# Startup loads of biases, gate weights and expert weights: where they are issued, which semaphore counts them and where the kernel waits

A Trainium2 kernel in raw Bass, reviewed for correctness before it was run.

## The reference

~~~python
import numpy as np
import jax
import jax.numpy as jnp
def _softmax(x, axis=-1):
    return jax.nn.softmax(x, axis=axis)
def _gelu(x):
    return jax.nn.gelu(x, approximate=True)
def _silu(x):
    return jax.nn.silu(x)
def _sigmoid(x):
    return jax.nn.sigmoid(x)
def _layernorm(x, axis=-1, eps=1e-05):
    m = jnp.mean(x, axis=axis, keepdims=True)
    v = jnp.var(x, axis=axis, keepdims=True)
    return (x - m) / jnp.sqrt(v + eps)
def _scatter_add(tgt, idx, src, axis=0):
    return tgt.at[idx].add(src)
def _segment_sum(src, seg, n):
    return jax.ops.segment_sum(src, seg, n)
kernel_name = 'mk_seq_preln_d2_jaxref_r8_e19150'
def setup_inputs(seed: int=0):
    np.random.seed(seed)
    _w = jnp.asarray
    def _L0_attn_setup():
        import jax, jax.numpy as jnp
        import numpy as np
        D_MODEL = 128
        N_HEADS = 16
        D_HEAD = D_MODEL // N_HEADS
        key = jax.random.key(seed)
        k1, k2, k3 = jax.random.split(key, 3)
        x = jax.random.normal(k1, (4, 256, D_MODEL), dtype=jnp.float32)
        s = 1.0 / np.sqrt(D_MODEL)
        W_qkv = jax.random.uniform(k2, (3 * D_MODEL, D_MODEL), dtype=jnp.float32, minval=-s, maxval=s)
        W_out = jax.random.uniform(k3, (D_MODEL, D_MODEL), dtype=jnp.float32, minval=-s, maxval=s)
        return {'x': x, 'W_qkv': W_qkv, 'W_out': W_out}
    _L0_attn_in = _L0_attn_setup()
    def _L0_ffn_setup():
        import jax, jax.numpy as jnp
        import numpy as np
        B, N, D = (4, 256, 128)
        SPARSITY = 0.01
        key = jax.random.key(seed)
        k1, k2, k3 = jax.random.split(key, 3)
        x = jax.random.normal(k1, (B, N, D), dtype=jnp.float32)
        spatial = jax.random.normal(k2, (D, D), dtype=jnp.float32) * 0.02
        freq = jnp.fft.fft(spatial, axis=-1)
        k = int(D * SPARSITY)
        mag = jnp.abs(freq)
        kth = jax.lax.top_k(mag, k)[0][:, -1:]
        w_sparse = jnp.where(mag >= kth, freq, 0.0 + 0j)
        bias = jax.random.normal(k3, (D,), dtype=jnp.float32) * 0.01
        return {'x': x, 'w_freq_real': jnp.real(w_sparse).astype(jnp.float32), 'w_freq_imag': jnp.imag(w_sparse).astype(jnp.float32), 'bias': bias}
    _L0_ffn_in = _L0_ffn_setup()
    def _L1_attn_setup():
        import jax, jax.numpy as jnp
        import numpy as np
        B, T, EMB, HEADS = (4, 256, 128, 16)
        CHUNK = EMB // HEADS
        key = jax.random.key(seed)
        kx, kq, kk, kv, ku = jax.random.split(key, 5)
        s = CHUNK ** (-0.5)
        return {'x': jax.random.normal(kx, (B, T, EMB), jnp.float32), 'Wq': jax.random.normal(kq, (CHUNK, CHUNK), jnp.float32) * s, 'Wk': jax.random.normal(kk, (CHUNK, CHUNK), jnp.float32) * s, 'Wv': jax.random.normal(kv, (CHUNK, CHUNK), jnp.float32) * s, 'Wu': jax.random.normal(ku, (EMB, EMB), jnp.float32) * EMB ** (-0.5), 'bu': jnp.zeros((EMB,), jnp.float32)}
    _L1_attn_in = _L1_attn_setup()
    def _L1_ffn_setup():
        import jax, jax.numpy as jnp
        import numpy as np
        B, S, D = (2, 128, 128)
        E, H, K, G = (8, 256, 2, 32)
        key = jax.random.key(seed)
        ks = jax.random.split(key, 5)
        return {'x': jax.random.normal(ks[0], (B, S, D), jnp.float32), 'wg1': jax.random.normal(ks[1], (D, G), jnp.float32) * 0.02, 'bg1': jnp.zeros((G,), jnp.float32), 'wg2': jax.random.normal(ks[2], (G, E), jnp.float32) * 0.02, 'w_in': jax.random.uniform(ks[3], (E, D, H), jnp.float32, -1.0 / D, 1.0 / D), 'w_out': jax.random.uniform(ks[4], (E, H, D), jnp.float32, -1.0 / H, 1.0 / H)}
    _L1_ffn_in = _L1_ffn_setup()
    _d = {'L0_attn_x': _L0_attn_in['x'], 'L0_attn_W_qkv': _L0_attn_in['W_qkv'], 'L0_attn_W_out': _L0_attn_in['W_out'], 'L0_ffn_w_freq_real': _L0_ffn_in['w_freq_real'], 'L0_ffn_w_freq_imag': _L0_ffn_in['w_freq_imag'], 'L0_ffn_bias': _L0_ffn_in['bias'], 'L1_attn_Wq': _L1_attn_in['Wq'], 'L1_attn_Wk': _L1_attn_in['Wk'], 'L1_attn_Wv': _L1_attn_in['Wv'], 'L1_attn_Wu': _L1_attn_in['Wu'], 'L1_attn_bu': _L1_attn_in['bu'], 'L1_ffn_wg1': _L1_ffn_in['wg1'], 'L1_ffn_bg1': _L1_ffn_in['bg1'], 'L1_ffn_wg2': _L1_ffn_in['wg2'], 'L1_ffn_w_in': _L1_ffn_in['w_in'], 'L1_ffn_w_out': _L1_ffn_in['w_out']}
    _x0 = _d['L0_attn_x']
    _d['L0_attn_x'] = jax.random.normal(jax.random.fold_in(jax.random.key(seed), 1), (4, 1024, 128), dtype=_x0.dtype)
    del _x0
    return _d
def reference(L0_attn_x, L0_attn_W_qkv, L0_attn_W_out, L0_ffn_w_freq_real, L0_ffn_w_freq_imag, L0_ffn_bias, L1_attn_Wq, L1_attn_Wk, L1_attn_Wv, L1_attn_Wu, L1_attn_bu, L1_ffn_wg1, L1_ffn_bg1, L1_ffn_wg2, L1_ffn_w_in, L1_ffn_w_out):
    def _L0_attn_ref(x, W_qkv, W_out):
        import jax, jax.numpy as jnp
        import numpy as np
        D_MODEL = 128
        N_HEADS = 16
        D_HEAD = D_MODEL // N_HEADS
        B, T, C = x.shape
        qkv = jnp.einsum('btc,oc->bto', x, W_qkv)
        q, k, v = jnp.split(qkv, 3, axis=-1)
        def split_heads(t):
            return t.reshape(B, T, N_HEADS, D_HEAD).transpose(0, 2, 1, 3)
        q, k, v = (split_heads(q), split_heads(k), split_heads(v))
        scale = D_HEAD ** (-0.5)
        scores = jnp.einsum('bhqd,bhkd->bhqk', q, k) * scale
        mask = jnp.triu(jnp.ones((T, T), dtype=bool), k=1)
        scores = jnp.where(mask, -jnp.inf, scores)
        att = jax.nn.softmax(scores, axis=-1)
        out = jnp.einsum('bhqk,bhkd->bhqd', att, v)
        out = out.transpose(0, 2, 1, 3).reshape(B, T, C)
        return jnp.einsum('btc,oc->bto', out, W_out)
    def _L0_ffn_ref(x, w_freq_real, w_freq_imag, bias):
        import jax, jax.numpy as jnp
        import numpy as np
        B, N, D = (4, 256, 128)
        SPARSITY = 0.01
        w = jax.lax.complex(w_freq_real, w_freq_imag)
        x_freq = jnp.fft.fft(x, axis=-1)
        y_freq = jnp.einsum('bnd,do->bno', x_freq, w)
        y = jnp.real(jnp.fft.ifft(y_freq, axis=-1))
        return y + bias
    def _L1_attn_ref(x, Wq, Wk, Wv, Wu, bu):
        import jax, jax.numpy as jnp
        import numpy as np
        B, T, EMB, HEADS = (4, 256, 128, 16)
        CHUNK = EMB // HEADS
        b, t, d = x.shape
        h = HEADS
        c = d // h
        xh = x.reshape(b, t, h, c)
        scale = d ** (-0.25)
        q = jnp.einsum('bthc,oc->btho', xh, Wq) * scale
        k = jnp.einsum('bthc,oc->btho', xh, Wk) * scale
        v = jnp.einsum('bthc,oc->btho', xh, Wv)
        scores = jnp.einsum('bihc,bjhc->bhij', q, k)
        i = jnp.arange(t)[:, None]
        j = jnp.arange(t)[None, :]
        scores = jnp.where(j > i, -jnp.inf, scores)
        attn = jax.nn.softmax(scores, axis=-1)
        y = jnp.einsum('bhij,bjhc->bihc', attn, v).reshape(b, t, d)
        return y @ Wu.T + bu
    def _L1_ffn_ref(x, wg1, bg1, wg2, w_in, w_out):
        import jax, jax.numpy as jnp
        import numpy as np
        B, S, D = (2, 128, 128)
        E, H, K, G = (8, 256, 2, 32)
        b, s, d = x.shape
        xt = x.reshape(-1, d)
        n = xt.shape[0]
        g = jax.nn.gelu(xt @ wg1 + bg1, approximate=False)
        logits = g @ wg2
        probs = jax.nn.softmax(logits, axis=-1)
        top_vals, top_idx = jax.lax.top_k(probs, K)
        gates = jnp.zeros_like(probs).at[jnp.arange(n)[:, None], top_idx].set(top_vals)
        h = jax.nn.gelu(jnp.einsum('nd,edh->enh', xt, w_in), approximate=False)
        o = jnp.einsum('enh,ehd->end', h, w_out)
        y = jnp.einsum('ne,end->nd', gates, o)
        return y.reshape(b, s, d)
    x = L0_attn_x
    x = x + _L0_attn_ref(_layernorm(x, axis=-1), L0_attn_W_qkv, L0_attn_W_out)
    x = x + _L0_ffn_ref(_layernorm(x, axis=-1), L0_ffn_w_freq_real, L0_ffn_w_freq_imag, L0_ffn_bias)
    x = x + _L1_attn_ref(_layernorm(x, axis=-1), L1_attn_Wq, L1_attn_Wk, L1_attn_Wv, L1_attn_Wu, L1_attn_bu)
    x = x + _L1_ffn_ref(_layernorm(x, axis=-1), L1_ffn_wg1, L1_ffn_bg1, L1_ffn_wg2, L1_ffn_w_in, L1_ffn_w_out)
    return x
_drawn_inputs = setup_inputs
def setup_inputs(seed=0):
    import zlib
    import numpy as np
    out = dict(_drawn_inputs(seed))
    spreads = {'L1_attn_bu': (0.0, 0.1), 'L1_ffn_bg1': (0.0, 0.8)}
    factors = {'L0_ffn_bias': 4.513,
     'L1_ffn_wg1': 8.0,
     'L1_ffn_wg2': 8.0,
     'L1_ffn_w_in': 8.0,
     'L1_ffn_w_out': 8.0}
    for name, (base, spread) in spreads.items():
        noise = np.random.default_rng([zlib.crc32(name.encode()), seed]).standard_normal(out[name].shape)
        drawn = base * np.exp(spread * noise) if base else spread * noise
        out[name] = jnp.asarray(drawn.astype(out[name].dtype))
    for name, factor in factors.items():
        out[name] = (out[name] * factor).astype(out[name].dtype)
    return out
~~~

## The kernel before

This version passed the check below.

Parts that the change does not touch are left out, as marked.

~~~python
import numpy as np
import concourse.bass as bass
from concourse import mybir
from contextlib import ExitStack
FP32 = mybir.dt.float32
BF16 = mybir.dt.bfloat16
ALU = mybir.AluOpType
ACT = mybir.ActivationFunctionType
AX = mybir.AxisListType
B, T, D = 4, 1024, 128
HEADS = 16
DH = D // HEADS
P = 128
TT = T // P
NT = B * TT
E, HID, G = 8, 256, 32
HJ = HID // P
EPS = 1e-5
SCALE = (DH ** -0.5, D ** -0.5)
GH = 4
GROUPS = HEADS // GH
Q_PART = (0, 1, 2, 0, 1, 0)
K_PART = (0, 0, 0, 1, 1, 2)
PARTS = 3
SPLIT = DH * len(Q_PART)
SHIFT = 2
SHIFT_ROW = 96
TWO_ONES = 1.0 + 0x3F80 / 2 ** 23
LOW = -1.0e30
C_ID, C_COS, C_SIN, C_NSIN, C_TRI, C_HEAD, C_TIE, C_END = np.cumsum([0, P, P, P, P, 512, HEADS, 64])
BANK = 512
SCORE_BANKS = 4
OUT_BANK = 4
RING_BANK, RING_DEPTH = 5, 3
SCORE_BANKFULS = [[(4, 0, 0)], [(0, 0, 0), (2, 0, P)], [(5, 0, 0)], [(1, 0, 0), (5, 4, 2 * P)], [(6, 0, 0)],
                  [(3, 0, 0)], [(7, 0, 0)], [(4, 4, 0), (6, 4, P)], [(7, 4, 0)]]
SCORE_FILLS = [(hh, n) for hh in range(GH) for n in range(len(SCORE_BANKFULS))]
NF = len(SCORE_FILLS)
NEXT = 12
FIRST_SHIFT_AT = 2
SHIFT_AT = 5
# ... lines 42 to 45 left out
STEP_UNITS = [
# ... lines 47 to 53 left out
STEPS = len(STEP_UNITS)
HALF_END = (1, 5)
UNITS = [len(x) for x in STEP_UNITS]
UNITS_PER_GROUP = sum(UNITS)
# ... lines 58 to 69 left out
FIRST_SLOT = (0, 8, 4, 0, 4, 8)
SLOTS = 9
# ... lines 72 to 145 left out
MASKED_STEPS = (0, 1, 4, 5)
def masked_number(g, s):
    return g * sum(UNITS[x] for x in MASKED_STEPS) + sum(UNITS[x] for x in MASKED_STEPS if x <= s)
LAG = 2
OUT_LAG = 2
COPY_BACK = 1
LAST_RING_SHARE = 0.85
VALUES_COST = 4
ORDER = {last: batch_order(last) for last in (False, True)}
RING = {last: [x for x in ORDER[last] if x[0] in ("score", "shift", "out")] for last in (False, True)}
FIRST = first_order()
FIRST_RING = [x for x in FIRST if x[0] in ("score", "shift")]
COPIES = {last: copies(ORDER[last]) for last in (False, True)}
RING_FIRST = len(FIRST_RING)
RING_BATCH = len(RING[False])
assert RING_BATCH % RING_DEPTH == 0
class Memory:
    def __init__(self, nc, ctx):
        def sb(name, shape, dt=FP32):
            return ctx.enter_context(nc.sbuf_tensor(name, shape, dt))
# ... lines 166 to 172 left out
        self.dft = sb("dft", [P, 2, P])
        self.bias_ffn = sb("bias_ffn", [P, D])
        self.bias_u = sb("bias_u", [P, D])
        self.v = sb("v", [P, NT, D])
        self.att = sb("att", [P, NT, D])
# ... lines 178 to 193 left out
        self.xn_t_all = self.v[:, :, :].rearrange("p (b t) d -> p b (t d)", b=B)
        self.vg = sb("vg", [P, 2, TT, GH, 32])
        self.out_t = sb("out_t", [P, T])
        self.max_a = sb("max_a", [P, 2, GH, TT])
        self.max_b = sb("max_b", [P, 2, GH, TT])
        self.shift = sb("shift", [P, SHIFT, GH, TT], BF16)
        self.shift_t = sb("shift_t", [SHIFT * GH * TT, P], BF16)
        self.scrap = sb("scrap", [P, RING_DEPTH, BANK], BF16)
        self.rden = sb("rden", [P, 2, 4 * GH])
        self.w_in = sb("w_in", [P, E, HID])
        self.w_out = sb("w_out", [P, E, HJ, D])
        self.wg1 = sb("wg1", [P, G])
        self.bg1 = sb("bg1", [G, 1])
        self.wg2 = sb("wg2", [G, E])
        self.gate_col = sb("gate_col", [P, 3, NT])
        self.psum = ctx.enter_context(nc.psum_tensor("psum", [P, 8, BANK], FP32))
        self.q_dram = nc.dram_tensor("q_split", (HEADS, PARTS, DH, B * T), BF16, kind="Internal").ap()
        self.k_dram = nc.dram_tensor("k_split", (HEADS, PARTS, DH, B * T), BF16, kind="Internal").ap()
    def split(self, odd, n):
        att = self.att[:, :, :].rearrange("p (n t) d -> p n (t d)", t=TT)
        slot = 3 * odd + n // 2
        place = att[:, slot, :] if slot < B else self.probs[:, 6 + slot - B, :]
        return place.bitcast(BF16)[:, (n % 2) * T:(n % 2 + 1) * T]
Q0, K0, V0, O0, Q1, K1, V1, O1, CIRC = range(9)
def past(count):
    return count + 1
def stand(engine, semaphore, value, passed):
    engine.wait_ge(semaphore, past(value))
    engine.sem_inc(passed, 1)
PREPARE_SEMAPHORES = ("ln_step", "std_ready", "xn_ready", "turned", "xnt_ready", "q_made", "k_made", "v_made", "high_made",
                      "rest_made", "middle_made", "low_made", "v_copied", "stored")
ATTENTION_SEMAPHORES = ("ring_filled", "ring_read", "shift_ready", "shift_loaded", "rows_loaded0", "rows_loaded1",
                        "rows_loaded2", "rows_loaded3", "unit_filled", "exp_done", "masked", "values_done", "vg_ready",
                        "out_copied", "den_ready", "max_step")
FINISH_SEMAPHORES = ("att_moved", "att_turned", "att_t_ready", "att_made", "att_added", "ln_step", "std_ready", "xn_ready",
                     "xn_turned", "xnt_ready", "ffn_made", "bias_added", "ffn_added", "gate_hidden", "gate_gelu",
                     "logits_made")
EXPERT_SEMAPHORES = ("logits_moved", "gate_exp", "gate_step", "hidden_made", "gelu_done", "expert_made", "mixed", "stored")
def setup(nc, m, dram, sem, phase_semaphores):
    ident = m.const[:, C_ID:C_COS]
    cos, sin, nsin = (m.const[:, c:c + P] for c in (C_COS, C_SIN, C_NSIN))
    loaded, head_loaded, repeated, made, used, half, ready = (
        sem(n) for n in ("setup_loaded", "setup_w8_loaded", "setup_w8_repeated", "setup_psum", "setup_evacuated",
                         "setup_half", "setup_ready"))
    x_loaded, bias_loaded, own = sem("setup_x_loaded"), sem("setup_bias_loaded"), sem("setup_memset")
    with nc.Block() as block:
        @block.sync
        def _(sp):
            sp.dma_start(m.const[:, :], dram["consts"]).then_inc(loaded, 16)
            sp.dma_start(m.raw[:, 0:3, :], dram["L0_attn_W_qkv"].rearrange("(n o) c -> o n c", o=P)).then_inc(loaded, 16)
            sp.dma_start(m.raw[:, 3, :], dram["L0_attn_W_out"]).then_inc(loaded, 16)
            sp.dma_start(m.raw[:, 4, :], dram["L1_attn_Wu"]).then_inc(loaded, 16)
            sp.dma_start(m.raw[:, 5, :], dram["L0_ffn_w_freq_real"]).then_inc(loaded, 16)
            sp.dma_start(m.raw[:, 6, :], dram["L0_ffn_w_freq_imag"]).then_inc(loaded, 16)
            sp.dma_start(m.x[:, :, :], dram["L0_attn_x"].rearrange("b (t p) d -> p (b t) d", p=P)).then_inc(x_loaded, 16)
            sp.dma_start(m.w_in[:, :, :], dram["L1_ffn_w_in"].rearrange("e d h -> d e h")).then_inc(m.experts_loaded, 16)
            sp.dma_start(m.w_out[:, :, :, :], dram["L1_ffn_w_out"].rearrange("e (j h) d -> h e j d", h=P)).then_inc(m.experts_loaded, 16)
            for semaphore in phase_semaphores:
                sp.sem_inc(semaphore, 1)
            sp.wait_ge(x_loaded, 16)
        @block.scalar
        def _(act):
            for n, name in enumerate(("L1_attn_Wq", "L1_attn_Wk", "L1_attn_Wv")):
                act.dma_start(m.w8[:, n, :], dram[name]).then_inc(head_loaded, 16)
            act.dma_start(m.bias_ffn[:, :], dram["L0_ffn_bias"].rearrange("(a d) -> a d", a=1).broadcast_to([P, D])).then_inc(bias_loaded, 16)
            act.dma_start(m.bias_u[:, :], dram["L1_attn_bu"].rearrange("(a d) -> a d", a=1).broadcast_to([P, D])).then_inc(bias_loaded, 16)
            act.dma_start(m.wg1[:, :], dram["L1_ffn_wg1"]).then_inc(bias_loaded, 16)
            act.dma_start(m.bg1[:, :], dram["L1_ffn_bg1"].rearrange("(g a) -> g a", a=1)).then_inc(bias_loaded, 16)
            act.dma_start(m.wg2[:, :], dram["L1_ffn_wg2"]).then_inc(bias_loaded, 16)
            act.wait_ge(bias_loaded, 5 * 16)
        @block.gpsimd
        def _(pool):
            nc.gpsimd.memset(m.vg[:, :, :, :, :], 0.0).then_inc(own, 1)
            nc.gpsimd.memset(m.eps[:, :], EPS).then_inc(own, 1)
            pool.wait_ge(own, 2)
            nc.gpsimd.memset(m.vg[:, :, :, :, DH:DH + 1], 1.0).then_inc(own, 1)
            pool.wait_ge(own, 3)
        @block.vector
        def _(dve):
            dve.wait_ge(head_loaded, 3 * 16)
            for n in range(3):
                nc.vector.tensor_copy(m.w8r[:, n, :, :], m.w8[:, n, :].unsqueeze(1).broadcast_to([DH, HEADS, DH])).then_inc(repeated, 1)
            dve.wait_ge(loaded, 6 * 16)
            nc.vector.tensor_copy(m.ident_bf[:, :], ident).then_inc(ready, 1)
            dve.wait_ge(made, 1)
            nc.vector.tensor_copy(m.w[:, Q0:O0 + 1, :].rearrange("p a b -> p (a b)"), m.psum[:, 0, :]).then_inc(used, 1)
            dve.wait_ge(made, 2)
            for n in range(3):
                nc.vector.tensor_tensor(
                    m.w[:, Q1 + n, :].rearrange("p (h o) -> p h o", o=DH),
                    m.psum[:, 1, n * DH:(n + 1) * DH].unsqueeze(1).broadcast_to([P, HEADS, DH]),
                    m.const[:, C_HEAD:C_TIE].unsqueeze(2).broadcast_to([P, HEADS, DH]), ALU.mult).then_inc(used, 1)
            nc.vector.tensor_copy(m.w[:, O1, :], m.psum[:, 1, P:2 * P]).then_inc(used, 1)
            dve.wait_ge(made, 3)
            nc.vector.tensor_copy(m.dft[:, :, :].rearrange("p a b -> p (a b)"), m.psum[:, 2, 0:2 * P]).then_inc(half, 1)
            dve.wait_ge(made, 4)
            nc.vector.tensor_scalar(m.w[:, CIRC, :], m.psum[:, 3, 0:P], 1.0 / D, None, ALU.mult).then_inc(used, 1)
            dve.wait_ge(used, 6)
            dve.wait_ge(ready, 1)
        @block.tensor
        def _(pe):
            pe.wait_ge(loaded, 6 * 16)
            for n in range(4):
                last = nc.tensor.transpose(m.psum[:, 0, n * P:(n + 1) * P], m.raw[:, n, :], ident)
            last.then_inc(made, 1)
            pe.wait_ge(repeated, 3)
            for n in range(3):
                nc.tensor.matmul(m.psum[:, 1, n * DH:(n + 1) * DH], m.w8r[:, n, :, :].rearrange("o h c -> o (h c)"),
                                 ident[0:DH, 0:DH], start=True, stop=True)
            nc.tensor.transpose(m.psum[:, 1, P:2 * P], m.raw[:, 4, :], ident).then_inc(made, 1)
            real, imag = m.raw[:, 5, :], m.raw[:, 6, :]
            nc.tensor.matmul(m.psum[:, 2, 0:P], real, cos, start=True, stop=False)
            nc.tensor.matmul(m.psum[:, 2, 0:P], imag, sin, start=False, stop=True)
            nc.tensor.matmul(m.psum[:, 2, P:2 * P], imag, cos, start=True, stop=False)
            nc.tensor.matmul(m.psum[:, 2, P:2 * P], real, nsin, start=False, stop=True).then_inc(made, 1)
            pe.wait_ge(half, 1)
            nc.tensor.matmul(m.psum[:, 3, 0:P], m.dft[:, 0, :], cos, start=True, stop=False)
            nc.tensor.matmul(m.psum[:, 3, 0:P], m.dft[:, 1, :], nsin, start=False, stop=True).then_inc(made, 1)
def statistics(nc, m, t, step):
    nc.vector.bn_stats(m.stats[:, t, :], m.x[:, t, :]).then_inc(step, 1)
PAIR = 2 * TT
LN_STEPS = 2 * PAIR + 1
def deviations(nc, m, act, pair, step, std_ready):
    tiles = slice(pair * PAIR, (pair + 1) * PAIR)
    act.wait_ge(step, past(LN_STEPS * pair + 2 * PAIR))
    nc.scalar.activation(m.std[:, tiles], m.mv[:, tiles, 1], ACT.Sqrt, bias=m.eps[:, :]).then_inc(std_ready, 1)
def normalise(nc, m, dve, pair, step, std_ready, turned, xn_ready):
    tiles = slice(pair * PAIR, (pair + 1) * PAIR)
    stand(dve, step, LN_STEPS * pair + PAIR, m.passed)
    for t in range(pair * PAIR, (pair + 1) * PAIR):
        nc.vector.bn_aggr(m.mv[:, t, :], m.stats[:, t, :]).then_inc(step, 1)
    dve.wait_ge(std_ready, past(pair + 1))
    nc.vector.reciprocal(m.rstd[:, tiles], m.std[:, tiles]).then_inc(step, 1)
    dve.wait_ge(step, past(LN_STEPS * (pair + 1)))
    for b in (2 * pair, 2 * pair + 1):
        if pair > 0:
            dve.wait_ge(turned, past(2 * (b - 1)))
        for t in range(TT):
            n = b * TT + t
            last = nc.vector.tensor_scalar(m.xn2[:, b % 2, t, :], m.x[:, n, :], m.mv[:, n, 0:1], m.rstd[:, n:n + 1],
                                           ALU.subtract, ALU.mult)
        last.then_inc(xn_ready, 1)
def transposes(nc, m, pe, src, bank, turned):
    for half in (0, 1):
        for t in range(4):
            last = nc.tensor.transpose(m.psum[:, bank + half, t * P:(t + 1) * P], src(4 * half + t), m.const[:, C_ID:C_COS])
        last.then_inc(turned, 1)
def project_tokens(nc, m, src_t, weight, bank, made):
    for t in range(TT):
        last = nc.tensor.matmul(m.psum[:, bank + t // 4, (t % 4) * P:(t % 4 + 1) * P], src_t[:, t * P:(t + 1) * P],
                                weight, start=True, stop=True)
    last.then_inc(made, 1)
STORES = 2 * PARTS * 16
def prepare(nc, m, layer, sems, rows_loaded):
    wq, wk, wv = ((Q0, K0, V0), (Q1, K1, V1))[layer]
    (ln_step, std_ready, xn_ready, turned, xnt_ready, q_made, k_made, v_made, high_made, rest_made, middle_made, low_made,
     v_copied, stored) = sems
    scales = (SCALE[layer], 1.0)
    QB, KB, VB = 2, 4, 6
    made = (q_made, k_made)
    def bank_pair(bank):
        return m.psum[:, bank:bank + 2, :].rearrange("p a b -> p (a b)")
    with nc.Block() as block:
        @block.vector
        def _(dve):
            for pair in range(B // 2):
                for t in range(pair * PAIR, (pair + 1) * PAIR):
                    nc.vector.bn_stats(m.stats[:, t, :], m.x[:, t, :]).then_inc(ln_step, 1)
                normalise(nc, m, dve, pair, ln_step, std_ready, turned, xn_ready)
            with dve.Fori(0, B // 2) as i:
                for odd in (0, 1):
                    dve.wait_ge(low_made, past(4 * i + 2 * odd))
                    for n, bank in ((0, QB), (1, KB)):
                        dve.wait_ge(high_made, past(4 * i + 2 * odd + n + 1))
                        nc.vector.scalar_tensor_tensor(m.rest[:, n, :], bank_pair(bank), scales[n], m.split(odd, 3 * n),
                                                       ALU.mult, ALU.subtract).then_inc(rest_made, 1)
                    dve.wait_ge(stored, past(2 * STORES * i))
                    for n in (0, 1):
                        dve.wait_ge(middle_made, past(4 * i + 2 * odd + n + 1))
                        nc.vector.tensor_tensor(m.split(odd, 3 * n + 2), m.rest[:, n, :], m.split(odd, 3 * n + 1),
                                                ALU.subtract).then_inc(low_made, 1)
        @block.scalar
        def _(act):
            v = m.v[:, :, :].rearrange("p (i k t) d -> p i k (t d)", k=2, t=TT)
            def copy_transposes(i):
                act.wait_ge(v_made, past(2 * i))
                for odd in (0, 1):
                    for half in (0, 1):
                        act.wait_ge(turned, past(4 * i + 2 * odd + half + 1))
                        nc.scalar.activation(m.xn2_t[:, odd, half * BANK:(half + 1) * BANK], m.psum[:, half, :],
                                             ACT.Copy).then_inc(xnt_ready, 1)
            def parts(i):
                act.wait_ge(stored, past(2 * STORES * i))
                for odd in (0, 1):
                    for n, bank in ((0, QB), (1, KB)):
                        act.wait_ge(made[n], past(2 * i + odd + 1))
                        nc.scalar.activation(m.split(odd, 3 * n), bank_pair(bank), ACT.Copy, scale=scales[n]).then_inc(high_made, 1)
                    act.wait_ge(v_made, past(2 * i + odd + 1))
                    nc.scalar.activation(v[:, i, odd, :], bank_pair(VB), ACT.Copy).then_inc(v_copied, 1)
                    for n in (0, 1):
                        act.wait_ge(rest_made, past(4 * i + 2 * odd + n + 1))
                        nc.scalar.activation(m.split(odd, 3 * n + 1), m.rest[:, n, :], ACT.Copy).then_inc(middle_made, 1)
            deviations(nc, m, act, 0, ln_step, std_ready)
            copy_transposes(0)
            deviations(nc, m, act, 1, ln_step, std_ready)
            parts(0)
            copy_transposes(1)
            parts(1)
        @block.tensor
        def _(pe):
            with pe.Fori(0, B // 2) as i:
                for odd in (0, 1):
                    pe.wait_ge(xn_ready, past(2 * i + odd + 1))
                    pe.wait_ge(xnt_ready, past(4 * i + 2 * odd))
                    transposes(nc, m, pe, lambda t: m.xn2[:, odd, t, :], 0, turned)
                for odd in (0, 1):
                    pe.wait_ge(xnt_ready, past(4 * i + 2 * odd + 2))
                    for n, weight, bank in ((0, wq, QB), (1, wk, KB)):
                        pe.wait_ge(rest_made, past(4 * i + 2 * odd - 1 + n) if odd else past(4 * i))
                        for half in (0, 1):
                            last = nc.tensor.matmul(m.psum[:, bank + half, :], m.w[:, weight, :],
                                                    m.xn2_t[:, odd, half * BANK:(half + 1) * BANK], start=True, stop=True)
                        last.then_inc(made[n], 1)
                    pe.wait_ge(v_copied, past(2 * i + odd))
                    project_tokens(nc, m, m.xn2_t[:, odd, :], m.w[:, wv, :], VB, v_made)
        @block.gpsimd
        def _(pool):
            if layer == 0:
                q_words, k_words = (rows[:, :, :, :].rearrange("p g h t -> p (g h t)").bitcast(FP32) for rows in (m.q_rows, m.k_rows))
                nc.gpsimd.memset(q_words, 0.0).then_inc(m.rows_set, 1)
                pool.wait_ge(m.rows_set, 1)
                nc.gpsimd.memset(k_words[0:SHIFT_ROW, :], 0.0).then_inc(m.rows_set, 1)
                nc.gpsimd.memset(k_words[SHIFT_ROW:P, :], TWO_ONES).then_inc(m.rows_set, 1)
        @block.sync
        def _(sp):
            dests = [d.rearrange("h r d (i k t) -> r i k h d t", k=2, t=T) for d in (m.q_dram, m.k_dram)]
            for i in range(B // 2):
                for odd in (0, 1):
                    for part, part_made in enumerate((high_made, middle_made, low_made)):
                        for n in (0, 1):
                            sp.wait_ge(part_made, past(4 * i + 2 * odd + n + 1))
                            sp.dma_start(dests[n][part, i, odd], m.split(odd, 3 * n + part)).then_inc(stored, 16)
                if i == 0:
                    sp.wait_ge(stored, past(2 * STORES))
                    sp.wait_ge(m.rows_set, 3)
                    for g in (0, 1):
                        load_rows(m, sp, g, 0, rows_loaded)
            if layer == 0:
                sp.wait_ge(m.experts_loaded, 2 * 16)
ROW_LOADS = (3 + len(K_PART)) * 16
def load_rows(m, engine, g, b, rows_loaded):
    src_q, src_k = (d.rearrange("(g h) r d (b t) -> g b r d h t", h=GH, b=B)[g % GROUPS, b] for d in (m.q_dram, m.k_dram))
    for first, count in ((0, 3), (3, 2), (5, 1)):
        engine.dma_start(m.q_rows[first * DH:(first + count) * DH, g % GROUPS, :, :],
                         src_q[0:count].rearrange("r d h t -> (r d) h t")).then_inc(rows_loaded[g % GROUPS], 16)
    for block, part in enumerate(K_PART):
        engine.dma_start(m.k_rows[block * DH:(block + 1) * DH, g % GROUPS, :, :],
                         src_k[part]).then_inc(rows_loaded[g % GROUPS], 16)
def attention(nc, m, layer, sems, stored):
    ring_filled, ring_read, shift_ready, shift_loaded = sems[0:4]
    rows_loaded = sems[4:4 + GROUPS]
    unit_filled, exp_done, masked, values_done, vg_ready, out_copied, den_ready, max_step = sems[4 + GROUPS:]
    UB = GROUPS * UNITS_PER_GROUP
    SB = GROUPS * STEPS
    MB = masked_number(GROUPS, -1)
    def units_of(order):
        return [x[1:] for x in order if x[0] == "unit"]
    def ring_count(b, n):
        return n if b is None else RING_FIRST + RING_BATCH * b + n
    def ring_bank(b, n):
        return RING_BANK + (n if b is None else RING_FIRST + n) % RING_DEPTH
    def group_count(b, g):
        return g if b is None else GROUPS * b + g
    def over_batches(engine, body):
        with engine.Fori(0, B - 1) as b:
            body(b, False)
        body(B - 1, True)
    with nc.Block() as block:
        @block.sync
        def _(sp):
            def store_shift(g, copied):
                sp.wait_ge(ring_read, past(copied))
                dst = m.q_rows[SHIFT_ROW:SHIFT_ROW + SHIFT, g % GROUPS, :, :].rearrange("s h (i t) -> s (h i) t", t=P)
                sp.dma_start(dst, m.shift_t[:, :]).then_inc(shift_loaded, 16)
            sp.wait_ge(stored, past(STORES * B))
            store_shift(0, FIRST_RING.index(("shift", 0)) + 1)
            def body(b, last):
                for g in range(GROUPS):
                    if not (last and g + 2 >= GROUPS):
                        sp.wait_ge(unit_filled, past(UB * b + UNITS_PER_GROUP * g))
                        load_rows(m, sp, g + 2, b + (g + 2) // GROUPS, rows_loaded)
                    if not (last and g + 1 >= GROUPS):
                        store_shift(g + 1, ring_count(b, RING[last].index(("shift", g + 1)) + 1))
# ... lines 487 to 489 left out
        def _(pe):
            def fill_ring(item, b, n):
# ... lines 492 to 495 left out
                if kind == "score":
                    hh, n_fill = item[2:]
                    buf = g % GROUPS
                    if (hh, n_fill) == (0, 0):
                        pe.wait_ge(rows_loaded[buf], past(ROW_LOADS * ((0 if b is None else b) + g // GROUPS + 1)))
                    for i, k0, col in SCORE_BANKFULS[n_fill]:
                        w = piece_width(i, k0)
# ... lines 503 to 603 left out
        def _(pool):
# ... lines 605 to 607 left out
            lay_values(0, 0)
            if layer == 1:
                nc.gpsimd.tensor_tensor(m.x[:, :, :], m.x[:, :, :], m.bias_u[:, :].unsqueeze(1).broadcast_to([P, NT, D]), ALU.add)
            def mask(unit, b):
                g, s, u = unit
# ... lines 613 to 637 left out
        def _(dve):
            def take(item, b, n):
# ... lines 640 to 673 left out
                else:
# ... lines 675 to 680 left out
                    dve.wait_ge(den_ready, past(2 * (GROUPS * b + g) + half + 1))
                    nc.vector.tensor_tensor(att, outs[:, :, :, 0:DH], rden.unsqueeze(3).broadcast_to([P, 4, GH, DH]),
                                            ALU.mult).then_inc(ring_read, 1)
            for n, item in enumerate(FIRST_RING):
# ... lines 685 to 689 left out
def finish(nc, m, layer, sems):
    (att_moved, att_turned, att_t_ready, att_made, att_added, ln_step, std_ready, xn_ready, xn_turned, xnt_ready, ffn_made,
     bias_added, ffn_added, gate_hidden, gate_gelu, logits_made) = sems
    wo = (O0, O1)[layer]
    moe = layer == 1
    TURNED, MADE = (0, 2), (4, 6)
    HIDDEN = (6, TURNED[1])
    gate_g = m.xn2_t[0:G, :, :]
    x = m.x[:, :, :].rearrange("p (b f t) d -> p b f (t d)", b=B, f=2)
    with nc.Block() as block:
        @block.tensor
        def _(pe):
# ... lines 702 to 711 left out
            with pe.Fori(0, B // 2) as i:
# ... lines 713 to 724 left out
                else:
                    xn_t = m.xn_t_all.rearrange("p (i k) c -> p i k c", k=2)
                    pe.wait_ge(xnt_ready, past(4 * i + 4))
                    for odd in (0, 1):
                        for half in (0, 1):
                            last = nc.tensor.matmul(m.psum[0:G, HIDDEN[odd] + half, :], m.wg1[:, :],
                                                    xn_t[:, i, odd, half * BANK:(half + 1) * BANK], start=True, stop=True)
                        last.then_inc(gate_hidden, 1)
                    for odd in (0, 1):
                        pe.wait_ge(gate_gelu, past(2 * i + odd + 1))
                        for t in range(TT):
                            last = nc.tensor.matmul(logits[:, i, odd, t, :], gate_g[:, odd, t * P:(t + 1) * P], m.wg2[:, :],
                                                    start=True, stop=True)
                        last.then_inc(logits_made, 1)
        @block.scalar
        def _(act):
# ... lines 741 to 750 left out
            for i in range(B // 2):
# ... lines 752 to 758 left out
                if moe:
                    for odd in (0, 1):
                        act.wait_ge(gate_hidden, past(2 * i + odd + 1))
                        act.wait_ge(logits_made, past(2 * i))
                        nc.scalar.activation(gate_g[:, odd, :], m.psum[0:G, HIDDEN[odd]:HIDDEN[odd] + 2, :].rearrange("p a b -> p (a b)"),
                                             ACT.Gelu, bias=m.bg1[:, :]).then_inc(gate_gelu, 1)
        @block.gpsimd
        def _(pool):
# ... lines 767 to 771 left out
            if not moe:
                for b in range(B):
                    pool.wait_ge(xn_ready, past(b + 1))
                    tokens = m.x[:, b * TT:(b + 1) * TT, :]
                    nc.gpsimd.tensor_tensor(tokens, tokens, m.bias_ffn[:, :].unsqueeze(1).broadcast_to([P, TT, D]),
                                            ALU.add).then_inc(bias_added, 1)
        @block.vector
# ... lines 779 to 796 left out
LOGITS = 4
def experts(nc, m, out, sems):
    logits_moved, gate_exp, gate_step, hidden_made, gelu_done, expert_made, mixed, stored = sems
    GELUS = E * HJ
    gate = m.gate
# ... lines 802 to 805 left out
    with nc.Block() as block:
        @block.tensor
        def _(pe):
            def hidden(b, e):
                for j in range(HJ):
                    if e > 0:
                        pe.wait_ge(gelu_done, past(GELUS * b + HJ * (e - 1) + j + 1))
                    for half in (0, 1):
                        last = nc.tensor.matmul(m.psum[:, 2 * j + half, :], m.w_in[:, e % E, j * P:(j + 1) * P],
                                                m.xn_t_all[:, b + e // E, half * BANK:(half + 1) * BANK], start=True, stop=True)
                    last.then_inc(hidden_made, 1)
            def expert(b, e):
# ... lines 818 to 821 left out
                for t in range(TT):
                    for j in range(HJ):
                        last = nc.tensor.matmul(m.psum[:, bank + t // 4, (t % 4) * P:(t % 4 + 1) * P],
                                                m.hidden[:, 2 * (e % 2) + j, t * P:(t + 1) * P], m.w_out[:, e, j, :],
                                                start=(j == 0), stop=(j == HJ - 1))
                last.then_inc(expert_made, 1)
# ... lines 828 to 852 left out
        def _(dve):
# ... lines 854 to 862 left out
            def over(col):
                return col.unsqueeze(2).broadcast_to([P, NT, E])
            logits = by_tile(m.psum[:, LOGITS, 0:NT * E])
            step(nc.vector.tensor_reduce(m.gate_col[:, 0, :], logits, axis=AX.X, op=ALU.max))
            nc.vector.tensor_tensor(by_tile(gate[:, 0, :]), logits, over(m.gate_col[:, 0, :]), ALU.subtract).then_inc(logits_moved, 1)
            dve.wait_ge(gate_exp, past(1))
            step(nc.vector.tensor_reduce(m.gate_col[:, 1, :], by_tile(gate[:, 1, :]), axis=AX.X, op=ALU.add))
            step(nc.vector.reciprocal(m.gate_col[:, 2, :], m.gate_col[:, 1, :]))
            step(nc.vector.tensor_tensor(by_tile(gate[:, 2, :]), by_tile(gate[:, 1, :]), over(m.gate_col[:, 2, :]), ALU.mult))
            one = by_tile(gate[:, 2, :]).unsqueeze(3).broadcast_to([P, NT, E, E])
            other = by_tile(gate[:, 2, :]).unsqueeze(2).broadcast_to([P, NT, E, E])
            pairs = [m.gate_pairs[:, n, :, :].rearrange("p (t i) j -> p t i j", i=E) for n in (0, 1)]
            flat_pairs = [m.gate_pairs[:, n, :, :].rearrange("p (t i) j -> p t (i j)", i=E) for n in (0, 1)]
            before = m.const[:, C_TIE:C_TIE + E * E].unsqueeze(1).broadcast_to([P, NT, E * E])
            nc.vector.tensor_tensor(pairs[0], other, one, ALU.is_gt).then_inc(gate_step, 1)
            steps[0] += 1
            step(nc.vector.tensor_tensor(pairs[1], other, one, ALU.is_equal))
            step(nc.vector.tensor_tensor(flat_pairs[1], flat_pairs[1], before, ALU.mult))
            step(nc.vector.tensor_tensor(flat_pairs[0], flat_pairs[0], flat_pairs[1], ALU.add))
            step(nc.vector.tensor_reduce(gate[:, 0, :], m.gate_pairs[:, 0, :, :], axis=AX.X, op=ALU.add))
            nc.vector.scalar_tensor_tensor(gate[:, 3, :], gate[:, 0, :], 2.0, gate[:, 2, :], ALU.is_lt, ALU.mult).then_inc(mixed, 1)
            with dve.Fori(0, B) as b:
                for e in range(E):
                    dve.wait_ge(expert_made, past(E * b + e + 1))
                    dve.wait_ge(mixed, past(E * b + e + 1))
                    bank = 4 + 2 * (e % 2)
                    for t in range(TT):
                        last = nc.vector.scalar_tensor_tensor(
                            xt[:, b, t, :], m.psum[:, bank + t // 4, (t % 4) * P:(t % 4 + 1) * P],
                            top[:, b, t, e:e + 1], xt[:, b, t, :], ALU.mult, ALU.add)
                    last.then_inc(mixed, 1)
        @block.sync
        def _(sp):
            with sp.Fori(0, B) as b:
                sp.wait_ge(mixed, past(E * b + E + 1))
                sp.dma_start(out.rearrange("b (t p) d -> b p t d", p=P)[b],
                             m.x[:, :, :].rearrange("p (b t) d -> p b t d", b=B)[:, b]).then_inc(stored, 16)
            sp.wait_ge(stored, past(16 * B))
def preln_two_layers(nc, dram, out):
    with ExitStack() as ctx:
        def sem(name):
            return ctx.enter_context(nc.semaphore(name))
        m = Memory(nc, ctx)
        m.passed = sem("passed")
        m.experts_loaded = sem("experts_loaded")
        m.rows_set = sem("rows_set")
        prep, att, fin = ([[sem(f"{kind}{layer}_{name}") for name in names] for layer in (0, 1)] for kind, names in
                          (("prep", PREPARE_SEMAPHORES), ("att", ATTENTION_SEMAPHORES), ("fin", FINISH_SEMAPHORES)))
        moe = [sem(f"moe_{name}") for name in EXPERT_SEMAPHORES]
        rows_loaded = [att[layer][4:4 + GROUPS] for layer in (0, 1)]
        setup(nc, m, dram, sem, [semaphore for phase in prep + att + fin + [moe] for semaphore in phase])
        for layer in (0, 1):
            prepare(nc, m, layer, prep[layer], rows_loaded[layer])
            attention(nc, m, layer, att[layer], prep[layer][-1])
            finish(nc, m, layer, fin[layer])
        experts(nc, m, out, moe)
def constants():
    n = np.arange(P)
    angle = 2.0 * np.pi * ((n[:, None] * n[None, :]) % P) / P
    cos, sin = np.cos(angle), np.sin(angle)
    tri = np.zeros((P, BANK))
    tri[:, BANK - P:] = np.where(n[None, :] > n[:, None], LOW, 0.0)
    head = (n[:, None] // DH == np.arange(HEADS)[None, :])
    e = np.arange(E)
    tie = np.broadcast_to((e[None, :] < e[:, None]).reshape(1, E * E), (P, E * E))
    return np.concatenate([np.eye(P), cos, sin, -sin, tri, head, tie], axis=1).astype(np.float32)
INPUTS = ["L0_attn_x", "L0_attn_W_qkv", "L0_attn_W_out", "L0_ffn_w_freq_real", "L0_ffn_w_freq_imag", "L0_ffn_bias",
          "L1_attn_Wq", "L1_attn_Wk", "L1_attn_Wv", "L1_attn_Wu", "L1_attn_bu", "L1_ffn_wg1", "L1_ffn_bg1",
          "L1_ffn_wg2", "L1_ffn_w_in", "L1_ffn_w_out"]
def kernel(**inputs):
    import concourse.bacc as bacc
    from concourse.bass_utils import run_bass_kernel_spmd
    nc = bacc.Bacc("TRN2", target_bir_lowering=False, num_devices=1)
    arrays, dram = {}, {}
    for name in INPUTS:
        a = np.ascontiguousarray(inputs[name])
        arrays[f"in_{name}"] = a
        dram[name] = nc.dram_tensor(f"in_{name}", a.shape, mybir.dt.from_np(a.dtype), kind="ExternalInput").ap()
    arrays["in_consts"] = constants()
    dram["consts"] = nc.dram_tensor("in_consts", arrays["in_consts"].shape, FP32, kind="ExternalInput").ap()
    out = nc.dram_tensor("out", (B, T, D), FP32, kind="ExternalOutput").ap()
    preln_two_layers(nc, dram, out)
    result = run_bass_kernel_spmd(nc, [arrays], core_ids=[0])
    return result.results[0]["out"]
~~~

## The change

The change shortens the setup phase by no longer waiting there for parameters that are only needed much later. The ScalarE queue still issues the two biases and the gate weights in setup, while the large expert weight loads move to the start of layer 0's prepare phase on the sync queue, behind the input load. All seven loads count on one semaphore, `late_loaded`, and the sync engine waits for the full count at the end of that prepare phase, before any consumer runs.

~~~diff
--- before.py
+++ after.py
@@ -234,9 +234,9 @@
     cos, sin, nsin = (m.const[:, c:c + P] for c in (C_COS, C_SIN, C_NSIN))
     loaded, head_loaded, repeated, made, used, half, ready = (
         sem(n) for n in ("setup_loaded", "setup_w8_loaded", "setup_w8_repeated", "setup_psum", "setup_evacuated",
                          "setup_half", "setup_ready"))
-    x_loaded, bias_loaded, own = sem("setup_x_loaded"), sem("setup_bias_loaded"), sem("setup_memset")
+    x_loaded, own = sem("setup_x_loaded"), sem("setup_memset")
     with nc.Block() as block:
         @block.sync
         def _(sp):
             sp.dma_start(m.const[:, :], dram["consts"]).then_inc(loaded, 16)
@@ -245,23 +245,20 @@
             sp.dma_start(m.raw[:, 4, :], dram["L1_attn_Wu"]).then_inc(loaded, 16)
             sp.dma_start(m.raw[:, 5, :], dram["L0_ffn_w_freq_real"]).then_inc(loaded, 16)
             sp.dma_start(m.raw[:, 6, :], dram["L0_ffn_w_freq_imag"]).then_inc(loaded, 16)
             sp.dma_start(m.x[:, :, :], dram["L0_attn_x"].rearrange("b (t p) d -> p (b t) d", p=P)).then_inc(x_loaded, 16)
-            sp.dma_start(m.w_in[:, :, :], dram["L1_ffn_w_in"].rearrange("e d h -> d e h")).then_inc(m.experts_loaded, 16)
-            sp.dma_start(m.w_out[:, :, :, :], dram["L1_ffn_w_out"].rearrange("e (j h) d -> h e j d", h=P)).then_inc(m.experts_loaded, 16)
             for semaphore in phase_semaphores:
                 sp.sem_inc(semaphore, 1)
             sp.wait_ge(x_loaded, 16)
         @block.scalar
         def _(act):
             for n, name in enumerate(("L1_attn_Wq", "L1_attn_Wk", "L1_attn_Wv")):
                 act.dma_start(m.w8[:, n, :], dram[name]).then_inc(head_loaded, 16)
-            act.dma_start(m.bias_ffn[:, :], dram["L0_ffn_bias"].rearrange("(a d) -> a d", a=1).broadcast_to([P, D])).then_inc(bias_loaded, 16)
-            act.dma_start(m.bias_u[:, :], dram["L1_attn_bu"].rearrange("(a d) -> a d", a=1).broadcast_to([P, D])).then_inc(bias_loaded, 16)
-            act.dma_start(m.wg1[:, :], dram["L1_ffn_wg1"]).then_inc(bias_loaded, 16)
-            act.dma_start(m.bg1[:, :], dram["L1_ffn_bg1"].rearrange("(g a) -> g a", a=1)).then_inc(bias_loaded, 16)
-            act.dma_start(m.wg2[:, :], dram["L1_ffn_wg2"]).then_inc(bias_loaded, 16)
-            act.wait_ge(bias_loaded, 5 * 16)
+            act.dma_start(m.bias_ffn[:, :], dram["L0_ffn_bias"].rearrange("(a d) -> a d", a=1).broadcast_to([P, D])).then_inc(m.late_loaded, 16)
+            act.dma_start(m.bias_u[:, :], dram["L1_attn_bu"].rearrange("(a d) -> a d", a=1).broadcast_to([P, D])).then_inc(m.late_loaded, 16)
+            act.dma_start(m.wg1[:, :], dram["L1_ffn_wg1"]).then_inc(m.late_loaded, 16)
+            act.dma_start(m.bg1[:, :], dram["L1_ffn_bg1"].rearrange("(g a) -> g a", a=1)).then_inc(m.late_loaded, 16)
+            act.dma_start(m.wg2[:, :], dram["L1_ffn_wg2"]).then_inc(m.late_loaded, 16)
         @block.gpsimd
         def _(pool):
             nc.gpsimd.memset(m.vg[:, :, :, :, :], 0.0).then_inc(own, 1)
             nc.gpsimd.memset(m.eps[:, :], EPS).then_inc(own, 1)
@@ -343,9 +340,9 @@
         last = nc.tensor.matmul(m.psum[:, bank + t // 4, (t % 4) * P:(t % 4 + 1) * P], src_t[:, t * P:(t + 1) * P],
                                 weight, start=True, stop=True)
     last.then_inc(made, 1)
 STORES = 2 * PARTS * 16
-def prepare(nc, m, layer, sems, rows_loaded):
+def prepare(nc, m, layer, dram, sems, rows_loaded):
     wq, wk, wv = ((Q0, K0, V0), (Q1, K1, V1))[layer]
     (ln_step, std_ready, xn_ready, turned, xnt_ready, q_made, k_made, v_made, high_made, rest_made, middle_made, low_made,
      v_copied, stored) = sems
     scales = (SCALE[layer], 1.0)
@@ -425,8 +422,11 @@
                 nc.gpsimd.memset(k_words[0:SHIFT_ROW, :], 0.0).then_inc(m.rows_set, 1)
                 nc.gpsimd.memset(k_words[SHIFT_ROW:P, :], TWO_ONES).then_inc(m.rows_set, 1)
         @block.sync
         def _(sp):
+            if layer == 0:
+                sp.dma_start(m.w_in[:, :, :], dram["L1_ffn_w_in"].rearrange("e d h -> d e h")).then_inc(m.late_loaded, 16)
+                sp.dma_start(m.w_out[:, :, :, :], dram["L1_ffn_w_out"].rearrange("e (j h) d -> h e j d", h=P)).then_inc(m.late_loaded, 16)
             dests = [d.rearrange("h r d (i k t) -> r i k h d t", k=2, t=T) for d in (m.q_dram, m.k_dram)]
             for i in range(B // 2):
                 for odd in (0, 1):
                     for part, part_made in enumerate((high_made, middle_made, low_made)):
@@ -438,9 +438,9 @@
                     sp.wait_ge(m.rows_set, 3)
                     for g in (0, 1):
                         load_rows(m, sp, g, 0, rows_loaded)
             if layer == 0:
-                sp.wait_ge(m.experts_loaded, 2 * 16)
+                sp.wait_ge(m.late_loaded, (2 + 5) * 16)
 ROW_LOADS = (3 + len(K_PART)) * 16
 def load_rows(m, engine, g, b, rows_loaded):
     src_q, src_k = (d.rearrange("(g h) r d (b t) -> g b r d h t", h=GH, b=B)[g % GROUPS, b] for d in (m.q_dram, m.k_dram))
     for first, count in ((0, 3), (3, 2), (5, 1)):
@@ -903,17 +903,17 @@
         def sem(name):
             return ctx.enter_context(nc.semaphore(name))
         m = Memory(nc, ctx)
         m.passed = sem("passed")
-        m.experts_loaded = sem("experts_loaded")
+        m.late_loaded = sem("late_loaded")
         m.rows_set = sem("rows_set")
         prep, att, fin = ([[sem(f"{kind}{layer}_{name}") for name in names] for layer in (0, 1)] for kind, names in
                           (("prep", PREPARE_SEMAPHORES), ("att", ATTENTION_SEMAPHORES), ("fin", FINISH_SEMAPHORES)))
         moe = [sem(f"moe_{name}") for name in EXPERT_SEMAPHORES]
         rows_loaded = [att[layer][4:4 + GROUPS] for layer in (0, 1)]
         setup(nc, m, dram, sem, [semaphore for phase in prep + att + fin + [moe] for semaphore in phase])
         for layer in (0, 1):
-            prepare(nc, m, layer, prep[layer], rows_loaded[layer])
+            prepare(nc, m, layer, dram, prep[layer], rows_loaded[layer])
             attention(nc, m, layer, att[layer], prep[layer][-1])
             finish(nc, m, layer, fin[layer])
         experts(nc, m, out, moe)
 def constants():
~~~

## The check

The check is the build for the chip, then a run in the instruction-level simulator with its race detector on. The run must end, and the outputs must be finite and agree with the reference within bounds. The ways it can end:

A. it passes
B. a data race: two accesses to the same memory (SBUF, PSUM or DRAM) that nothing orders, a PSUM bank conflict among them
C. a semaphore race: a wait that different increments can meet, or an increment or clear that is not ordered with a wait and can change what the wait sees
D. deadlock or hang: instructions wait on each other for ever, whether the build finds the cycle, the simulator stops, or the run times out
E. NaN or inf turns up in an output or on the way
F. wrong values: finite, but they differ from the reference by more than the check allows
G. a read of memory that was never written or still holds another tile's data, or an access out of bounds
H. the build refuses the kernel: no space, an operand or instruction that the hardware rules do not allow, or a check of the builder such as low-precision accumulation
I. the chip stops the program with an error

## The review, before the run

**Consumers against the new wait.** The single wait is now `sp.wait_ge(m.late_loaded, (2 + 5) * 16)` at the end of `prepare` for layer 0.
- `bias_ffn` is read by GpSimd in `finish` under `if not moe`, which is layer 0 and a later block.
- `bias_u` is read by GpSimd in `attention` under `if layer == 1`.
- `wg1`, `bg1` and `wg2` are read in `finish` for layer 1.
- `w_in` and `w_out` are read by `experts`.

The visible code of `setup` and layer 0's `prepare` reads none of the seven. GpSimd in `prepare` only sets `q_rows` and `k_rows`, and ScalarE uses `m.eps`, a memset finished in setup.

**Does an SP wait cover other engines?** The passing version already relied on block ends for this. SP alone waited for `x_loaded`, yet VectorE reads `m.x` in the next block. Pool alone waited for `own`, yet ScalarE reads `m.eps`. SP alone waited for `experts_loaded`, yet PE reads `w_in`. The five ScalarE-queue loads now use the same ordering.

**Counts.** ScalarE issues five loads of 16 and SP issues two, both under `layer == 0` and outside any loop. The total is 7 × 16 = 112, and the wait asks for exactly 112. The Trainium skill's "DMA: Bandwidth & Descriptors" warns that a partial count on a semaphore shared by transfers in flight does not say whose data landed. Here the only wait is for the grand total, so no subset can meet it. Nothing increments `late_loaded` afterwards, and it is not in `phase_semaphores`, so omitting the `past` offset is right.

**Two queues on one semaphore.** This is the place that deserves the least trust, because the shown code otherwise keeps each DMA semaphore to one issuing queue. The increments from ScalarE and SP are unordered with each other. With a single wait at the sum, every order gives the same result, so a semaphore race needs another wait or increment, and none is visible.

**Transfers in flight over a block end.** The expert loads already crossed from setup into `prepare`. The five small loads now do the same. Their destinations are `sb(...)` allocations of their own. The tensors from `w_in` to `wg2` are allocated after the omitted `Memory` lines, so no view there can alias them. `split` uses `att` and `probs`, which are separate.

**What the removed ScalarE wait also ordered.** It counted only its five loads. `head_loaded` is waited for by VectorE, `loaded` by VectorE and PE, `x_loaded` by SP, and `own` by Pool. VectorE still waits for its last writes through `used` and `ready`.

**Deadlock.** The two new SP transfers in `prepare` have no wait before them, and the final wait depends only on transfers already issued. No engine must act after that wait for it to be met.

**Build and names.** The `prepare(nc, m, layer, dram, prep[layer], rows_loaded[layer])` call matches the new signature. `m.late_loaded` is created before `setup` runs. Every shown use of `bias_loaded` and `experts_loaded` is gone. One semaphore fewer is used and SBUF is unchanged. Both expert access patterns are the same text as before, so shapes and descriptor counts do not change.

**Uninitialised reads and numerics.** The same bytes reach the same places before the first read, and no arithmetic changes.

**Reuse.** Each of the seven destinations is loaded once, with no later write in the shown code.

Chances: A 93%, B 2%, C 2%, D 1%, E 0.3%, F 0.4%, G 0.5%, H 0.6%, I 0.2%.

Forecast: A.

## The result

The version passed the check.

## Which parts matter

Each of these was run through the same check:

- the change without its part at lines 238 to 238 (from `x_loaded, bias_loaded, own = sem("setup_x_loaded"), sem("setup_bias_lo`) of the kernel before: passed the check

## Why

The change moves waits and issue points, and computes nothing differently. It holds if each of the seven destinations is filled before its first reader and if the one remaining wait means what it says. The check passed, so within the simulator both held.

**The count.** ScalarE issues five loads in `setup`, each ending in `.then_inc(m.late_loaded, 16)`. SP issues two more in `prepare`, under `if layer == 0:` and before the loop over `i`. That makes 5 × 16 + 2 × 16 = 112, and the only wait shown is `sp.wait_ge(m.late_loaded, (2 + 5) * 16)`, also 112. A wait at the grand total is met only when every transfer has given its whole share, whatever the order across the two queues.

**Slips in the count (not run).** Keeping the old `2 * 16` after merging the semaphores would let any 32 increments satisfy the wait. ScalarE's five loads alone give 80, so `w_in` and `w_out` could still be in flight. Writing `past(112)`, that is 113, would never be met: `late_loaded` is not among the `phase_semaphores` that SP raises by one, and SP would wait for ever.

**From SP's wait to the other engines.** GpSimd, ScalarE, PE and the rest do not wait on `late_loaded` themselves. They rely on the end of the `prepare` block. That block ends order all engines is supported by the version before: SP alone ran `sp.wait_ge(x_loaded, 16)`, while VectorE opens the next block with `nc.vector.bn_stats(m.stats[:, t, :], m.x[:, t, :])` and no wait on that load. That version passed with the race detector on.

**First readers.** `bias_ffn` is read by GpSimd in layer 0's `finish`. `bias_u` is read in `attention` under `if layer == 1:`. `wg1`, `bg1` and `wg2` serve the gate in layer 1's `finish`, and `w_in` and `w_out` serve `experts`. All lie after layer 0's `prepare` block. A reader of one of the five small tensors placed inside that `prepare` would have lost its ordering when `act.wait_ge(bias_loaded, 5 * 16)` went; none is shown there.

**Progress.** The two moved loads have no wait before them in `prepare`. The final wait depends only on transfers already issued, so it closes no cycle.

**The run with a part left out.** With line 238 kept as it was, `bias_loaded` is allocated and never used, and that version passed too. So dropping the old semaphore is tidying; neither the pass nor the ordering depends on it.

**Not settled.** No run separates the merged semaphore from the moved loads, or tests a smaller threshold. Whether setup became faster is not shown. Readers in the lines left out cannot be listed, but `setup` and `prepare` are printed whole, so any such reader lies in a block after layer 0's `prepare`.

## On a chip

The pass says nothing about the real arrival order or the time saved when the expert loads run beside the early work of `prepare`. By the Trainium skill's "DMA: Bandwidth & Descriptors", a transfer's data is known to have landed only at its full 16, and a DMA semaphore should start at 0; by the code, nothing but its seven loads raises `late_loaded`, and it is waited for only at the total of all seven, so the order of arrival should not matter. No chip run is shown.

## The review in hindsight

The forecast was right. Two steps decided it. The first was adding up 7 × 16 = 112 and noting that "the only wait is for the grand total, so no subset can meet it". The second was pointing to SP's lone wait on `x_loaded` in the passing version as evidence that a block end orders the other engines.

The place it trusted least, one semaphore fed from two queues, was closed by the same sum, and the pass agrees.

One argument was narrower than it looked. The aliasing step covers "The tensors from `w_in` to `wg2`", which are allocated after the omitted `Memory` lines. `bias_ffn` and `bias_u` are allocated before the omitted lines 178 to 193, so the allocation-order argument does not reach them; for these two the review had only that they are separate `sb(...)` tensors. The pass gives no sign of trouble there.

It also listed "One semaphore fewer is used" among its checks. The run that kept `bias_loaded` shows that this had no bearing on the outcome.

## What to carry to other kernels

When loads are moved later or their waits merged, list the first reader of each destination and find the wait, and the block end or semaphore, that stands between them. When several transfers share one semaphore, add up every increment, over every trip, that can have been issued by the time of the wait, and distrust a wait below that total; the Trainium skill's "DMA: Bandwidth & Descriptors" warns that a smaller count does not tell whose data has landed. Check too whether the semaphore carries a starting offset, so that the threshold is neither one short nor one too high.
